# Layer 3 pipeline: counter reads split by PSUM bank between ScalarE and VectorE, side work spread over trips by a running load estimate, and a shared VectorE reciprocal root

A Trainium2 kernel in Tile, reviewed for correctness before it was run.

## The reference

~~~python
import numpy as np
import jax
import jax.numpy as jnp
def _softmax(x, axis=-1):
    return jax.nn.softmax(x, axis=axis)
def _gelu(x):
    return jax.nn.gelu(x, approximate=True)
def _silu(x):
    return jax.nn.silu(x)
def _sigmoid(x):
    return jax.nn.sigmoid(x)
def _layernorm(x, axis=-1, eps=1e-5):
    m = jnp.mean(x, axis=axis, keepdims=True)
    v = jnp.var(x, axis=axis, keepdims=True)
    return (x - m) / jnp.sqrt(v + eps)
def _scatter_add(tgt, idx, src, axis=0):
    return tgt.at[idx].add(src)
def _segment_sum(src, seg, n):
    return jax.ops.segment_sum(src, seg, n)
kernel_name = 'mk_adj_resnorm_d4_adj_64_5ce835'
def setup_inputs(seed: int = 0):
    np.random.seed(seed)
    _w = jnp.asarray
    def _rec_inputs():
        import jax
        import jax.numpy as jnp
        _gk = jax.random.key(seed)
        x = 0.5001 + 0.2887 * jax.random.normal(jax.random.fold_in(_gk, 1), (3327, 64), jnp.float32)
        _w = (1.0 + jnp.arange(3327, dtype=jnp.float32)) ** -0.5
        _w = _w / _w.mean()
        _pij = jnp.clip(0.00480914 * _w[:, None] * _w[None, :], 0.0, 1.0)
        _a = jax.random.uniform(jax.random.fold_in(_gk, 2), (3327, 3327)) < _pij
        _a = jnp.logical_or(_a, jnp.eye(3327, dtype=bool))
        _af = _a.astype(jnp.float32)
        _af = _af * jax.random.uniform(jax.random.fold_in(_gk, 3), (3327, 3327), jnp.float32, 0.05, 1)
        adj = _af
        return x, adj
    x, adj = _rec_inputs()
    def _L0_gnn_setup():
        import jax, jax.numpy as jnp
        import numpy as np
        N = 10000
        DIM = 64
        F_CONST = 1.0
        B_CONST = 0.1
        R_CONST = 0.01
        key = jax.random.key(seed)
        k1, k2 = jax.random.split(key)
        t = jnp.zeros((1,), dtype=jnp.float32)
        x = jax.random.uniform(k1, (N, DIM), dtype=jnp.float32)
        A = jax.random.uniform(k2, (N, N), dtype=jnp.float32)
        return {'t': t, 'x': x, 'A': A}
    _L0_gnn_all = _L0_gnn_setup()
    _L0_gnn_in = {k: v for k, v in _L0_gnn_all.items() if k in ('t', )}
    del _L0_gnn_all
    def _L1_gnn_setup():
        import jax, jax.numpy as jnp
        import numpy as np
        N, D = (1024, 64)
        C = 1.0
        MIN_NORM = 1e-15
        PROJ_EPS = 0.004
        def _artanh(z):
            return jnp.arctanh(jnp.clip(z, -1.0 + 1e-07, 1.0 - 1e-07))
        def _mobius_add(x, y, c):
            x2 = jnp.sum(x * x, -1, keepdims=True)
            y2 = jnp.sum(y * y, -1, keepdims=True)
            xy = jnp.sum(x * y, -1, keepdims=True)
            num = (1.0 + 2.0 * c * xy + c * y2) * x + (1.0 - c * x2) * y
            den = 1.0 + 2.0 * c * xy + c * c * x2 * y2
            return num / jnp.maximum(den, MIN_NORM)
        def _lambda_x(p, c):
            return 2.0 / jnp.maximum(1.0 - c * jnp.sum(p * p, -1, keepdims=True), MIN_NORM)
        def _logmap0(p, c):
            sqrt_c = c ** 0.5
            pn = jnp.maximum(jnp.linalg.norm(p, axis=-1, keepdims=True), MIN_NORM)
            return _artanh(sqrt_c * pn) * p / (sqrt_c * pn)
        def _logmap(p1, p2, c):
            sub = _mobius_add(-p1, p2, c)
            sn = jnp.maximum(jnp.linalg.norm(sub, axis=-1, keepdims=True), MIN_NORM)
            lam = _lambda_x(p1, c)
            sqrt_c = c ** 0.5
            return 2.0 / (sqrt_c * lam) * _artanh(sqrt_c * sn) * sub / sn
        def _expmap(u, p, c):
            sqrt_c = c ** 0.5
            un = jnp.maximum(jnp.linalg.norm(u, axis=-1, keepdims=True), MIN_NORM)
            second = jnp.tanh(sqrt_c * _lambda_x(p, c) * un / 2.0) * u / (sqrt_c * un)
            return _mobius_add(p, second, c)
        def _proj(x, c):
            sqrt_c = c ** 0.5
            n = jnp.maximum(jnp.linalg.norm(x, axis=-1, keepdims=True), MIN_NORM)
            maxnorm = (1.0 - PROJ_EPS) / sqrt_c
            return jnp.where(n > maxnorm, x / n * maxnorm, x)
        key = jax.random.key(seed)
        k1, k2, k3 = jax.random.split(key, 3)
        x = 0.1 * jax.random.normal(k1, (N, D), jnp.float32)
        x = _proj(x, C)
        adj = (jax.random.uniform(k2, (N, N)) < 0.02).astype(jnp.float32)
        att_W = jax.random.normal(k3, (2 * D, 1), jnp.float32) / np.sqrt(2 * D).astype(np.float32)
        att_b = jnp.zeros((1,), jnp.float32)
        return {'x': x, 'adj': adj, 'att_W': att_W, 'att_b': att_b}
    _L1_gnn_all = _L1_gnn_setup()
    _L1_gnn_in = {k: v for k, v in _L1_gnn_all.items() if k in ('att_W', 'att_b', )}
    del _L1_gnn_all
    def _L2_gnn_setup():
        import jax, jax.numpy as jnp
        import numpy as np
        HOP = 2
        N = 16384
        HIDDEN = 64
        key = jax.random.key(seed)
        k1, k2, k3 = jax.random.split(key, 3)
        user_embs = jax.random.normal(k1, (N, HIDDEN), dtype=jnp.float32)
        adj = jax.random.uniform(k2, (N, N), dtype=jnp.float32)
        limit = float(np.sqrt(6.0 / (2 * HIDDEN + HIDDEN)))
        W = jax.random.uniform(k3, (HOP, 2 * HIDDEN, HIDDEN), dtype=jnp.float32, minval=-limit, maxval=limit)
        return {'user_embs': user_embs, 'adj': adj, 'W': W}
    _L2_gnn_all = _L2_gnn_setup()
    _L2_gnn_in = {k: v for k, v in _L2_gnn_all.items() if k in ('W', )}
    del _L2_gnn_all
    def _L3_gnn_setup():
        import jax, jax.numpy as jnp
        import numpy as np
        N, D_IN, D_OUT = (8192, 64, 64)
        MAX_NEIGH = 100
        DECAY = 0.5
        key = jax.random.key(seed)
        k1, k2, k3, k4 = jax.random.split(key, 4)
        stdv = 1.0 / np.sqrt(D_OUT)
        inputs = {'input': jax.random.normal(k1, (N, D_IN), dtype=jnp.float32), 'adj': jax.random.randint(k2, (N, N), 0, 2).astype(jnp.float32), 'weight': jax.random.uniform(k3, (D_IN, D_OUT), minval=-stdv, maxval=stdv, dtype=jnp.float32), 'bias': jax.random.uniform(k4, (D_OUT,), minval=-stdv, maxval=stdv, dtype=jnp.float32)}
        return inputs
    _L3_gnn_all = _L3_gnn_setup()
    _L3_gnn_in = {k: v for k, v in _L3_gnn_all.items() if k in ('weight', 'bias', )}
    del _L3_gnn_all
    return {
        "x": x,
        "adj": adj,
        "L0_gnn_t": _L0_gnn_in["t"],
        "L1_gnn_att_W": _L1_gnn_in["att_W"],
        "L1_gnn_att_b": _L1_gnn_in["att_b"],
        "L2_gnn_W": _L2_gnn_in["W"],
        "L3_gnn_weight": _L3_gnn_in["weight"],
        "L3_gnn_bias": _L3_gnn_in["bias"],
    }
def reference(x, adj, L0_gnn_t, L1_gnn_att_W, L1_gnn_att_b, L2_gnn_W, L3_gnn_weight, L3_gnn_bias):
    import jax
    import jax.numpy as jnp
    def _L0_gnn_ref(t, x, A):
        import jax, jax.numpy as jnp
        import numpy as np
        N = 10000
        DIM = 64
        F_CONST = 1.0
        B_CONST = 0.1
        R_CONST = 0.01
        Ax = A @ x
        outer = R_CONST * jnp.sum(x * Ax, axis=1, keepdims=True)
        return F_CONST - B_CONST * x - outer
    def _L1_gnn_ref(x, adj, att_W, att_b):
        import jax, jax.numpy as jnp
        import numpy as np
        N, D = (1024, 64)
        C = 1.0
        MIN_NORM = 1e-15
        PROJ_EPS = 0.004
        def _artanh(z):
            return jnp.arctanh(jnp.clip(z, -1.0 + 1e-07, 1.0 - 1e-07))
        def _mobius_add(x, y, c):
            x2 = jnp.sum(x * x, -1, keepdims=True)
            y2 = jnp.sum(y * y, -1, keepdims=True)
            xy = jnp.sum(x * y, -1, keepdims=True)
            num = (1.0 + 2.0 * c * xy + c * y2) * x + (1.0 - c * x2) * y
            den = 1.0 + 2.0 * c * xy + c * c * x2 * y2
            return num / jnp.maximum(den, MIN_NORM)
        def _lambda_x(p, c):
            return 2.0 / jnp.maximum(1.0 - c * jnp.sum(p * p, -1, keepdims=True), MIN_NORM)
        def _logmap0(p, c):
            sqrt_c = c ** 0.5
            pn = jnp.maximum(jnp.linalg.norm(p, axis=-1, keepdims=True), MIN_NORM)
            return _artanh(sqrt_c * pn) * p / (sqrt_c * pn)
        def _logmap(p1, p2, c):
            sub = _mobius_add(-p1, p2, c)
            sn = jnp.maximum(jnp.linalg.norm(sub, axis=-1, keepdims=True), MIN_NORM)
            lam = _lambda_x(p1, c)
            sqrt_c = c ** 0.5
            return 2.0 / (sqrt_c * lam) * _artanh(sqrt_c * sn) * sub / sn
        def _expmap(u, p, c):
            sqrt_c = c ** 0.5
            un = jnp.maximum(jnp.linalg.norm(u, axis=-1, keepdims=True), MIN_NORM)
            second = jnp.tanh(sqrt_c * _lambda_x(p, c) * un / 2.0) * u / (sqrt_c * un)
            return _mobius_add(p, second, c)
        def _proj(x, c):
            sqrt_c = c ** 0.5
            n = jnp.maximum(jnp.linalg.norm(x, axis=-1, keepdims=True), MIN_NORM)
            maxnorm = (1.0 - PROJ_EPS) / sqrt_c
            return jnp.where(n > maxnorm, x / n * maxnorm, x)
        x_tan = _logmap0(x, C)
        left = x_tan @ att_W[:D] + att_b
        right = x_tan @ att_W[D:]
        adj_att = jax.nn.sigmoid(left + right.T) * adj
        x_local = _logmap(x[:, None, :], x[None, :, :], C)
        support_t = jnp.einsum('ij,ijd->id', adj_att, x_local)
        return _proj(_expmap(x, support_t, C), C)
    def _L2_gnn_ref(user_embs, adj, W):
        import jax, jax.numpy as jnp
        import numpy as np
        HOP = 2
        N = 16384
        HIDDEN = 64
        x = user_embs
        for k in range(HOP):
            agg = adj @ x
            x = jnp.tanh(jnp.concatenate([agg, x], axis=1) @ W[k])
        return x
    def _L3_gnn_ref(input, adj, weight, bias):
        import jax, jax.numpy as jnp
        import numpy as np
        N, D_IN, D_OUT = (8192, 64, 64)
        MAX_NEIGH = 100
        DECAY = 0.5
        support = input @ weight
        mask = (adj != 0).astype(support.dtype)
        rank = jnp.cumsum(mask, axis=1)
        deg = rank[:, -1:]
        k = jnp.minimum(deg, float(MAX_NEIGH))
        pos = rank - (deg - k)
        w = mask * jnp.where(pos > 0, DECAY ** (k - pos), 0.0)
        out = w @ support + bias
        return out
    x = _layernorm(x + _L0_gnn_ref(L0_gnn_t, x, adj), axis=-1)
    x = _layernorm(x + _L1_gnn_ref(x, adj, L1_gnn_att_W, L1_gnn_att_b), axis=-1)
    x = _layernorm(x + _L2_gnn_ref(x, adj, L2_gnn_W), axis=-1)
    x = _layernorm(x + _L3_gnn_ref(x, adj, L3_gnn_weight, L3_gnn_bias), axis=-1)
    return x
~~~

## The kernel before

This version passed the check below.

Parts that the change does not touch are left out, as marked.

~~~python
from contextlib import ExitStack
import numpy as np
import concourse.bass as bass
import concourse.tile as tile
from concourse import mybir
from concourse.masks import make_identity
from concourse._compat import with_exitstack
F32 = mybir.dt.float32
BF16 = mybir.dt.bfloat16
I16 = mybir.dt.int16
I32 = mybir.dt.int32
AF = mybir.ActivationFunctionType
ALU = mybir.AluOpType
AX = mybir.AxisListType
PSUM = bass.MemoryType.PSUM
P = 128
N = 3327
NB = 26
NP = NB * P
D = 64
CW = 416
HALF = NP // 2
NBH = NB // 2
def slot(jb):
    return 2 * (jb % NBH) + jb // NBH
CPH = HALF // CW
QW = NP // 4
CPQ = QW // CW
EARLY = 4
LATE = 3
UNDER_WAY = 4
MORE = 1
CLAMP = 127.0
FIRST_T = 8
BATCH_T = 2
MASKS = 6
LOADS = 4
LN_EPS = 1e-5
MIN_NORM = 1e-15
ATANH_MAX = float(np.float32(1.0 - 1e-7))
MAX_NORM = 1.0 - 0.004
MIN_DIST2 = 1e-7
MAX_EXP = 43.0
NEAR_VAR = 0.05
MIN_VAR = 1e-6
LOG_NORM = float(np.arctanh(np.float64(ATANH_MAX)))
CUBIC_LEAD = -0.4082944518361063
CUBIC_ROOT = -1.39229596292
CUBIC_SHIFT = 0.0453813261445
CUBIC_PLUS = 2 * CUBIC_ROOT - 1
CUBIC_REST = 1.75705840270866
NEIGH = 100
GROUP = 7
LEAD = 3
AHEAD = 5
STEP = float(2**7)
ROOT_BITS = float(0x5F375A86)
ROOT_FACTOR = -0.0263671875
# ... lines 59 to 70 left out
):
    nc = tc.nc
    const = ctx.enter_context(tc.tile_pool(name="const", bufs=1))
    small = ctx.enter_context(tc.tile_pool(name="small", bufs=2))
    xpool = ctx.enter_context(tc.tile_pool(name="xpool", bufs=2))
    early = ctx.enter_context(tc.tile_pool(name="early", bufs=1))
    dram = ctx.enter_context(tc.tile_pool(name="dram", bufs=1, space=bass.MemoryType.DRAM))
    x0 = xpool.tile([P, NB, D], F32, tag="x", name="x0")
# ... lines 79 to 82 left out
    ident = const.tile([P, P], F32, name="ident")
    make_identity(nc, ident)
    lj = const.tile([P, NB, D], F32, name="lj")
# ... lines 86 to 94 left out
    ones = const.tile([P, 1], F32, name="ones")
    nc.vector.memset(ones, 1.0)
    attw_dg = const.tile([P, 4], F32, name="attw_dg")
    nc.vector.memset(attw_dg, 0.0)
    attb_sb = const.tile([P, 1], F32, name="attb_sb")
# ... lines 100 to 106 left out
    warm = const.tile([P, 1], F32, name="warm_r")
    nc.scalar.activation(warm, ones, AF.Sqrt)
    kept = {}
    for jb in range(NB - 1, NB - EARLY - 1, -1):
        kept[jb] = early.tile([P, NP], F32, name=f"kept_{jb}")
# ... lines 112 to 115 left out
    w2_dg = const.tile([P, 4, P], F32, name="w2_dg")
    both_m = const.tile([P, 2 * P], F32, name="both_m")
    w3_dg = both_m[:, P:]
    b3_sb = const.tile([P, 1], F32, name="b3_sb")
# ... lines 120 to 122 left out
    attw_sb = const.tile([D, 2], F32, name="attw_sb")
# ... lines 124 to 132 left out
    real = const.tile([P, NB], F32, name="real")
# ... lines 134 to 138 left out
    tri = const.tile([P, P], BF16, name="tri")
# ... lines 140 to 156 left out
    center2 = const.tile([P, D], F32, name="center2")
    nc.vector.tensor_tensor(center2, center[:, :D], center[:, D:], ALU.add)
    all_m = const.tile([P, P + 2], F32, name="all_m")
# ... lines 160 to 164 left out
    but_last = const.tile([P, 2], F32, name="but_last")
# ... lines 166 to 168 left out
    def block(pool, jb, **kw):
        at = pool.tile([P, NP], F32, **kw)
# ... lines 171 to 176 left out
    def stat(tag):
        return small.tile([P, NB], F32, tag=tag, name=tag)
    def dot(nat, a, b, tag):
        prod = nat.tile([P, NB, D], F32, tag="prod", name=f"prod_{tag}")
# ... lines 181 to 186 left out
        return r
    def rsqrt(v, tag, w=NB):
        r0 = stat(f"{tag}_r0")[:, :w]
        nc.scalar.activation(r0, v, AF.Sqrt)
# ... lines 191 to 206 left out
    def to_columns(ps, src, width, dst, name):
        for g in range(0, NB, 4):
            n = min(4, NB - g)
            pt = ps.tile([P, 4 * P], F32, tag="pt", name=f"pt_{name}_{g}")
# ... lines 211 to 216 left out
    def stack_columns(ps, src, dst, name):
        pairs = by_half(src)
        for g in range(0, NBH, 4):
            n = min(4, NBH - g)
            pt = ps.tile([P, 4 * P], F32, tag="pt", name=f"pt_{name}_{g}")
# ... lines 222 to 229 left out
    def to_rows(ps, src, width, name):
        per = 512 // width
        for g, n in ((0, 7), (7, 6), (13, 7), (20, 6)):
            pt = ps.tile([P, per, width], F32, tag="pr", name=f"pr_{name}_{g}")
# ... lines 234 to 240 left out
    def centred_weights(ps):
        pw = ps.tile([P, P], F32, name="pw_3")
# ... lines 243 to 245 left out
    def layers(ctx, x2, x3, begun_here, kept, ready, ahead_ctx, strm):
        cols = x2.rearrange("p n d -> p (n d)")
        carry = ctx.enter_context(tc.tile_pool(name="carry", bufs=1, reuse_waits="tile"))
        upto = carry.tile([P, 64], BF16, name="upto")
        nc.gpsimd.memset(upto[:, :32], 1.0)
        nc.gpsimd.memset(upto[:, 32:], 0.0)
        tb = carry.tile([P, 2, CW], BF16, name="tb")
        over = carry.tile([P, NP], BF16, name="over")
        t_rows = dram.tile([NB + 1, NP], BF16, name="t_rows")
        more_ctx = ExitStack()
        tm = more_ctx.enter_context(
            tc.tile_pool(name="tmask", bufs=1, reuse_waits="tile")
        ).tile([P, NP], BF16, name="tm")
        more = more_ctx.enter_context(tc.tile_pool(name="more", bufs=MORE, reuse_waits="tile"))
# ... lines 260 to 266 left out
        def load():
            if to_load:
                q = to_load.pop(0)
                h, jb = steps[q]
                ahead[q] = l3w.tile([P, HALF], F32, tag="ah", bufs=LOADS, name=f"ah_{h}_{jb}")
# ... lines 272 to 274 left out
        resident = {}
        def both_masks(jb, at):
            nc.vector.tensor_scalar(at, blocks[jb], 0.0, None, ALU.not_equal)
            resident[jb] = at
# ... lines 279 to 284 left out
        def masks(q):
            h, jb = steps[q]
            mask[q] = l3m.tile([P, HALF], BF16, tag="mask", name=f"mask_{h}_{jb}")
# ... lines 288 to 292 left out
        def turned_by_squares(src, dst):
            Q = 32
# ... lines 295 to 304 left out
        def to_stack(ps, src, dst, g, n, copy, name):
            pt = ps.tile([P, 4 * P], F32, tag="pt", name=f"pt_{name}_{g}")
# ... lines 307 to 312 left out
        def node_products(ps, hT, w, g, n, name):
            pt = ps.tile([P, 4, 2, D], F32, tag="pn", name=f"pn_{name}_{g}")
# ... lines 315 to 322 left out
        l3c = ctx.enter_context(
            tc.tile_pool(name="l3c", bufs=1, space=PSUM, side="right", reuse_waits="tile")
        )
        banks = [l3c.tile([P, 2, 512], F32, name=f"cnt_{c}") for c in range(2)]
# ... lines 327 to 348 left out
        def t_counts():
            while t_made:
                jb, h, m = t_made.pop(0)
                for c in range(CPH):
                    nc.tensor.matmul(
                        t_ps[h][c * 32 : (c + 1) * 32, :], upto[:, 31 - jb : 63 - jb],
                        m[:, c * CW : (c + 1) * CW], start=(h, c) not in t_begun,
                        stop=len(t_done) == NB, skip_group_check=True,
                    )
                    t_begun.add((h, c))
        def t_out():
            for h in range(2):
                nc.vector.tensor_scalar(tb[:, h], t_ps[h], CLAMP, None, ALU.min)
            for c in range(CPH):
                nc.gpsimd.dma_start(
                    by_chunk(t_rows)[c], tb[c * 32 : c * 32 + NB + 1]
                )
        def first_masks():
            firsts = by_chunk(adjT.rearrange("(b p) i -> p b i", p=P)[0])
            m0 = l3m.tile([P, HALF], BF16, tag="mask", name="m0").bitcast(F32)
            m0 = m0.rearrange("p (h k) -> p h k", h=2)
            nc.gpsimd.memset(m0, 0.0)
            for c in range(CPH):
                nc.gpsimd.dma_start(m0[c * 32 : c * 32 + NB], firsts[c])
            return m0
        def first_weights(m0):
            nc.vector.tensor_scalar(m0, m0, 0.0, (NEIGH + 1) * STEP, ALU.not_equal, ALU.mult)
            nc.vector.scalar_tensor_tensor(m0, tb, -STEP, m0, op0=ALU.mult, op1=ALU.add)
            nc.vector.tensor_scalar(tb.bitcast(I16), m0, 0.0, None, ALU.max)
        with tc.tile_pool(
            name="l2p", bufs=2 if begun_here else 1, space=PSUM, reuse_waits="tile"
        ) as l2p:
            t_ps += [
                l2p.tile([P, 512], F32, bufs=1, tag=f"t{h}", name=f"t_{h}")[:, :CW]
                for h in range(2)
            ]
            for k in range(2):
# ... lines 386 to 388 left out
                def turned(i):
                    to_stack(l2p, x2, hT, *groups[i], nc.scalar.copy, "x2")
                groups = fours if k else threes
                def top(i, copy=nc.vector.tensor_copy):
                    g, n = groups[i]
                    pn = node_products(l2p, hT, w2_dg[:, 2 * k, :], g, n, f"l2_{k}")
                    copy(by_half(hw)[:, g : g + n], pn)
                def bottom(c):
                    nc.tensor.matmul(
                        acc[c], w2_dg[:, 2 * k + 1, :], hT[:, c * CW : (c + 1) * CW],
                        start=c not in begun, stop=False, skip_group_check=True,
                    )
                    begun.add(c)
                def add(c, jb, last=False):
                    for h in range(2):
                        o = h * HALF + c * CW
                        nc.tensor.matmul(
                            acc[c][h * D : (h + 1) * D, :], hw[:, slot(jb), :],
                            blocks[jb][:, o : o + CW], start=c not in begun, stop=last,
                            skip_group_check=True,
                        )
# ... lines 410 to 439 left out
                if k == 0 and not begun_here:
# ... lines 441 to 456 left out
                    warm_t = small.tile([P, 1], F32, tag="warm", name="warm_t")
# ... lines 458 to 474 left out
                for i, jb in enumerate(order):
# ... lines 476 to 494 left out
                    if k == 0 and begun_here:
                        if i == 8:
                            for c in range(CPH):
                                bottom(c)
                            warm_t = small.tile([P, 1], F32, tag="warm", name="warm_t")
# ... lines 500 to 513 left out
                for c in range(CPH):
                    chunk_end(c)
                last = sorted(list(seen)[-UNDER_WAY - MORE :], key=lambda jb: jb not in held)
                ready = {jb: seen[jb] for jb in last}
                hT = nxt
        def count(c, q):
            for e in range(2):
                of = slice((2 * c + e) * CW, (2 * c + e + 1) * CW)
                nc.tensor.matmul(
                    cnt[c][:, e, :], tri, mask[q][:, of], start=True, stop=True,
                    skip_group_check=True,
                )
        def read(c, q, vector):
            if q >= len(steps):
                return
            h, jb = steps[q]
            w = l3w.tile(
                [P, 2, CW], BF16, tag=f"w{c}", bufs=LEAD + GROUP + 2, name=f"w_{h}_{jb}_{c}"
            )
            if vector:
                nc.vector.tensor_scalar(w.bitcast(I16), cnt[c], 0.0, None, ALU.max)
            else:
                nc.scalar.activation(w.bitcast(I16), cnt[c], AF.Relu)
            ws[q, c] = w
        def advance(c, q):
            if q + 1 >= len(steps):
                return
            count(c, q + 1)
        def rsqrt_of(v, w):
            nc.vector.tensor_scalar(v, v, 1.0 / D, LN_EPS, ALU.mult, ALU.add)
            return rsqrt(v, "ln", w)
        def spread(v, n):
            return v.unsqueeze(2).to_broadcast([P, n, D])
        ahead_ctx.close()
        more_ctx.close()
        l3m = ctx.enter_context(tc.tile_pool(name="l3m", bufs=MASKS, reuse_waits="tile"))
        m0 = first_masks()
        here = list(resident)
        rest = [jb for jb in range(NB) if jb not in resident]
        rest.sort(key=lambda jb: next(i for i, g in enumerate((10, 7, 4, 0)) if jb % NBH >= g))
        for h in range(2):
            n = len(here) - (5 if h == 0 else 0)
            mixed = here[:-n]
            late_here = here[-n:]
            for i, jb in enumerate(rest):
                mixed.append(jb)
                while late_here and (i + 1) * n >= (n - len(late_here) + 1) * len(rest):
                    mixed.append(late_here.pop(0))
            steps += [(h, jb) for jb in mixed]
        for q, (h, jb) in enumerate(steps):
            if jb in resident:
                mask[q] = resident[jb][:, h * HALF : (h + 1) * HALF]
        to_load += [q for q in range(len(steps)) if q not in mask]
        to_mask = list(to_load)
        consumed = list(to_load)
        l3n = ctx.enter_context(tc.tile_pool(name="l3n", bufs=1, reuse_waits="tile"))
        hid = l3n.tile([P, NB, D], F32, name="hid")
        sq = l3n.tile([P, NB, D], F32, name="sq")
        var = stat("l_var")
        s12 = l3n.tile([P, NB, 2, D], BF16, name="s12")
        s3 = l3n.tile([P, NB, D], BF16, name="s3")
        rr = sq
        l3w = ctx.enter_context(tc.tile_pool(name="l3w", bufs=2, reuse_waits="tile"))
        sf = l3n.tile([P, 2, P], BF16, name="sf")
# ... lines 578 to 580 left out
        y_all, e_all, p_all = (l3n.tile([P, NB], F32, name=f"root_{k}") for k in "yep")
        parts = ((10, 3), (7, 3), (4, 3), (0, 4))
        A, B, C, E = range(4)
# ... lines 584 to 592 left out
        def finish(l3t, i):
            g, n = parts[i]
            pt = l3t.tile([P, 4, 2 * P], F32, tag="both", name=f"both_{i}")
            for k in range(n):
                nc.tensor.matmul(
                    pt[:, k, :], nxt[:, (g + k) * P : (g + k + 1) * P], both_m,
                    start=True, stop=True,
                )
            both[i] = [
# ... lines 602 to 605 left out
        def sums(i):
            nc.vector.tensor_reduce(var[:, slots(i)], sq[:, slots(i)], axis=AX.X, op=ALU.add)
        def roots(sl):
            v, y, t, p = (t[:, sl] for t in (var, y_all, e_all, p_all))
            tt, stt = nc.vector.tensor_tensor, nc.vector.scalar_tensor_tensor
            nc.vector.tensor_scalar(v, v, LN_EPS, None, ALU.add)
# ... lines 612 to 621 left out
        def scaled(i, src, dst):
            n = parts[i][1]
            r = halves(y_all[:, slots(i)].unsqueeze(2).to_broadcast([P, 2 * n, D]))
            nc.vector.scalar_tensor_tensor(
                halves(dst[:, slots(i)]), src, ROOT_FACTOR, r, op0=ALU.mult, op1=ALU.mult
            )
        def factor(i):
            scaled(i, both[i][1], rr)
        def x3_of(i):
            scaled(i, both[i][0], x3)
        def x3_later(i):
            scaled(i, halves(x3[:, slots(i)]), x3)
        def hid_out(i):
            nc.scalar.copy(halves(x3[:, slots(i)]), both[i][0])
        def first_part(i):
            nc.scalar.copy(s12[:, slots(i), 0, :], rr[:, slots(i)])
        def rest_of(i):
            sl = slots(i)
            nc.vector.tensor_tensor(rr[:, sl], rr[:, sl], s12[:, sl, 0, :], ALU.subtract)
        def other_parts(i):
            sl = slots(i)
            nc.scalar.copy(s12[:, sl, 1, :], rr[:, sl])
            nc.gpsimd.tensor_tensor(s3[:, sl], rr[:, sl], s12[:, sl, 1, :], ALU.subtract)
        with tc.tile_pool(name="l3t", bufs=2, space=PSUM, reuse_waits="tile") as l3t:
            chunk_end(3)
            with_x2(3)
            chunk_end(2)
            with_x2(2)
            masks(to_mask.pop(0))
            finish(l3t, A)
            squares(A)
# ... lines 653 to 660 left out
            sums(B)
            first_part(A)
            count(0, 0)
            read(0, 0, False)
            rest_of(A)
            chunk_end(0)
            roots(slots(B))
            with_x2(0)
            other_parts(A)
            finish(l3t, C)
            count(1, 0)
# ... lines 672 to 674 left out
            read(1, 0, False)
            sums(C)
            first_part(B)
            finish(l3t, E)
            rest_of(B)
            hid_out(C)
            squares(E)
            advance(0, 0)
            masks(to_mask.pop(0))
            masks(to_mask.pop(0))
            sums(E)
            read(0, 1, False)
            advance(1, 0)
            roots(slice(0, 2 * sum(parts[C])))
            read(1, 1, False)
            advance(0, 1)
            read(0, 2, False)
            advance(1, 1)
            read(1, 2, False)
# ... lines 694 to 697 left out
        l3a = ctx.enter_context(
            tc.tile_pool(name="l3a", bufs=2, space=PSUM, reuse_waits="tile")
        )
        acc, later = {}, []
        def acc_tile(name):
            return l3a.tile([P, 2, 512], F32, tag="acc", name=name)
        def products(q, c):
# ... lines 705 to 708 left out
            def high(q, c):
                for e in range(2):
                    nc.tensor.matmul(
                        acc[h, c][:, e, :], s12[:, slot(jb)].rearrange("p t d -> p (t d)"),
                        ws[q, c][:, e, :], start=first, stop=last,
                    )
            if c and q % NB == NB - 4:
                first_products(h)
            later.append((q, c))
            if not last:
                high(q, c)
            if last or c and len(later) == 2 * GROUP:
                for ql, cl in later:
                    if last and cl != c:
                        continue
                    for e in range(2):
                        nc.tensor.matmul(
                            acc[h, cl][e * D : (e + 1) * D, e, :], s3[:, slot(steps[ql][1]), :],
                            ws[ql, cl][:, e, :], start=False, stop=False,
                        )
                later[:] = [ql for ql in later if last and ql[1] > c]
                if last:
                    high(q, c)
        def first_rows():
            for cg in range(CPH):
                e = cg % 2
                for h in range(2):
                    at = slice(cg * 32 + h * NBH, cg * 32 + (h + 1) * NBH)
                    yield lambda at=at, h=h, e=e: (
                        nc.sync.dma_start(
                            sf[at, 0, :], s12[:1, h::2].rearrange("p n t d -> p n (t d)")
                        ),
                        nc.sync.dma_start(sf[at, 1, e * D : (e + 1) * D], s3[:1, h::2]),
                    )
        def first_products(h):
            for part in range(2):
                for cg in range(CPH):
                    of = slice(cg * 32, (cg + 1) * 32)
                    nc.tensor.matmul(
                        acc[h, cg // 2][:, cg % 2, :], sf[of, part], tb[of, h],
                        start=False, stop=False,
                    )
        def sums_out(h):
            accT = cols
            to = [
                accT[:, 2 * c * CW : 2 * (c + 1) * CW].rearrange("p (e k) -> p e k", e=2)
                for c in range(2)
            ]
            nc.scalar.activation(to[0], acc[h, 0], AF.Identity, bias=b3_sb)
            nc.vector.tensor_scalar(to[1], acc[h, 1], b3_sb, None, ALU.add)
            return accT
        def by_node(accT, pr, s):
            for b in range(s.start, s.stop):
                nc.tensor.matmul(
                    pr[:, b - s.start, :], accT[:, b * P : (b + 1) * P], center2,
                    start=True, stop=True,
                )
        def places(tile):
            return tile.rearrange("p e k -> p (e k)")[:, : NBH * D].rearrange(
                "p (n d) -> p n d", d=D
            )
        def in_half(h):
            return (by_half(t)[:, :, h] for t in (x3, hid, sq))
        def store(queue, h, hh, s):
            o = h * HALF
            last = min(s.stop, (N - o) // P)
            queue.dma_start(
                out[o + s.start * P : o + last * P].rearrange("(c p) d -> p c d", p=P),
                hh[:, s.start : last],
            )
            return last < s.stop
        def half_out(h, accT):
            pr = places(acc_tile(f"pr_o_{h}"))
            xh, hh, sh = in_half(h)
            v = small.tile([P, NBH], F32, tag="v_out", name=f"v_out_{h}")
            by_node(accT, pr, slice(0, 6))
            yield
            by_node(accT, pr[:, 6:], slice(6, NBH))
            yield
            parts = (slice(0, 8), slice(8, NBH))
            for s in parts:
                nc.vector.tensor_tensor(hh[:, s], pr[:, s], xh[:, s], ALU.add)
                nc.scalar.activation(sh[:, s], hh[:, s], AF.Square)
            yield
            for s in parts:
                nc.vector.tensor_reduce(v[:, s], sh[:, s], axis=AX.X, op=ALU.add)
            yield
            r = rsqrt_of(v, NBH)
            yield
            for s in parts:
                nc.vector.tensor_tensor(
                    hh[:, s], hh[:, s], spread(r[:, s], s.stop - s.start), ALU.mult
                )
                store(nc.sync, h, hh, s)
                yield
        def last_out(h, accT):
            xh, hh, sh = in_half(h)
            v = small.tile([P, NBH], F32, tag="v_out", name=f"v_out_{h}")
            parts = (slice(0, 6), slice(6, 10), slice(10, NBH))
            prs = [places(t) for t in (*banks, acc_tile(f"pr_o_{h}"))]
            for pr, s in zip(prs, parts):
                by_node(accT, pr, s)
            def added(k):
                s = parts[k]
                nc.vector.tensor_tensor(hh[:, s], prs[k][:, : s.stop - s.start], xh[:, s], ALU.add)
                nc.scalar.activation(sh[:, s], hh[:, s], AF.Square)
            def summed(k):
                s = parts[k]
# ... lines 817 to 823 left out
            r0, r = (small.tile([P, NBH], F32, tag=f"last_{k}", name=f"last_{k}") for k in range(2))
            nc.vector.tensor_scalar(v, v, 1.0 / D, LN_EPS, ALU.mult, ALU.add)
            nc.scalar.activation(r0, v, AF.Sqrt)
            nc.vector.reciprocal(r0, r0)
            nc.vector.tensor_tensor(r, v, r0, ALU.mult)
            nc.vector.tensor_tensor(r, r, r0, ALU.mult)
            nc.vector.scalar_tensor_tensor(r, r, -3.0, r0, op0=ALU.add, op1=ALU.mult)
            rows = N - h * HALF - (NBH - 1) * P
            for s, queue in zip(parts[::-1], (nc.sync, nc.scalar, nc.sync)):
                nc.vector.scalar_tensor_tensor(
                    hh[:, s], hh[:, s], -0.5, spread(r[:, s], s.stop - s.start),
                    op0=ALU.mult, op1=ALU.mult,
                )
                if s.stop == NBH:
                    nc.scalar.dma_start(out[N - rows :], hh[:rows, NBH - 1])
                store(queue, h, hh, s)
        def firsts_weighted():
            nonlocal m0
            first_weights(m0)
            m0 = None
        first_out = None
        with_step = [
            lambda: other_parts(B), lambda: first_part(C), lambda: rest_of(C),
            lambda: other_parts(C), lambda: first_part(E), lambda: rest_of(E),
            lambda: other_parts(E), lambda: x3_later(C), lambda: x3_later(E), firsts_weighted,
            *first_rows(),
        ]
        products(0, 0)
        advance(1, 2)
        products(0, 1)
        for q in range(LEAD, len(steps) + LEAD + 1):
            turn = q == NB + LEAD
            while consumed and consumed[0] <= q:
                consumed.pop(0)
            at_work = len(consumed) - len(to_mask) + (m0 is not None)
            one_more = bool(to_mask) and at_work < MASKS
            read(0, q, False)
            if turn:
                first_out = half_out(0, sums_out(0))
            read(1, q, q % 2 == 1 or not one_more)
            if with_step:
                with_step.pop(0)()
            if one_more:
                masks(to_mask.pop(0))
            p = q - LEAD if q < NB + LEAD else q - LEAD - 1
            for c in range(2):
                if p and not turn:
                    products(p, c)
                if q < len(steps):
                    advance(c, q)
                if turn:
                    next(first_out)
            if first_out is not None and not turn:
                next(first_out, None)
        last_out(1, sums_out(1))
    with tc.tile_pool(name="l1", bufs=1) as l1:
        def l1_stat(name):
            return l1.tile([P, NB], F32, name=name)
# ... lines 882 to 888 left out
        vq = l1.tile([P, 3, NB], F32, name="vq")
        rq = l1.tile([P, 2, NB], F32, name="rq")
        r2 = l1.tile([P, 2, NB], F32, name="r2")
        flag = l1.tile([1, 1], I32, name="flag")
        xc = xpool.tile([P, NB, D], F32, tag="x", name="xc")
        vec, sca = nc.vector.tensor_tensor, nc.vector.tensor_scalar
        stt = nc.vector.scalar_tensor_tensor
        with tc.tile_pool(name="l1a", bufs=1) as l1a, tc.tile_pool(
            name="l1ap", bufs=1, space=PSUM
        ) as l1ap:
            v = l1a.tile([P, NB], F32, name="v")
            sums = l1a.tile([P, NB], F32, name="sums")
            sq = l1a.tile([P, NB, D], F32, name="sq_c")
            xT = l1a.tile([P, HALF], F32, name="xT_0")
            idle = l1ap.tile([P, 4 * P], F32, name="idle")
            for _ in range(3):
                nc.tensor.matmul(idle, ident, center_4, start=True, stop=True)
            pw = l1ap.tile([P, 4], F32, name="pw")
            attw_c = l1a.tile([P, 4], F32, name="attw_c")
# ... lines 908 to 920 left out
            pr = l1ap.tile([P, NBH, 2, 2], F32, name="pr")
            turned = []
            for i, g in enumerate(range(0, NBH, 4)):
                n = min(4, NBH - g)
                pt = l1ap.tile([P, 4 * P], F32, tag="pt", bufs=4, name=f"pt_x_{g}")
# ... lines 926 to 944 left out
            lows = small.tile([P, 1], F32, tag="lows", name="lows")
            nc.vector.tensor_reduce(lows, low, axis=AX.X, op=ALU.add)
            root = l1a.tile([P, 2, NB], F32, name="root")
            n_low = l1ap.tile([1, 1], F32, name="n_low")
# ... lines 949 to 964 left out
            t = l1a.tile([P, 2, NB], F32, name="t")
# ... lines 966 to 981 left out
        def near_sphere(mT, ljT_0, xm, sq_e, t_e, rows_63):
            with tc.tile_pool(name="n1", bufs=1, reuse_waits="tile") as n1, tc.tile_pool(
                name="n1w", bufs=2, reuse_waits="tile"
            ) as n1w, tc.tile_pool(
                name="n1c", bufs=1, space=PSUM, reuse_waits="tile"
            ) as n1c, ExitStack() as pairs:
                first_ps = ExitStack()
                n1p = first_ps.enter_context(
                    tc.tile_pool(name="n1p", bufs=1, space=PSUM, reuse_waits="tile")
                )
                ljT = [ljT_0, n1.tile([P, HALF], F32, name="ljT_1")]
                ri = mT.rearrange("p (n d) -> p n d", d=D)
                riT = n1.tile([P, HALF], F32, name="riT")
                n1r = pairs.enter_context(
                    tc.tile_pool(name="n1r", bufs=4, side="right", reuse_waits="tile")
                )
                n1l = pairs.enter_context(
                    tc.tile_pool(name="n1l", bufs=1, side="right", reuse_waits="tile")
                )
                lb = n1l.tile([P, NP], F32, name="lb")
                lfT = n1.tile([NB, P], F32, name="lfT")
                lf_rows = dram.tile([NB, P], F32, name="lf_rows")
                xv = n1.tile([P, NB, D], F32, name="xv")
                lbh = lb.rearrange("p (h k) -> p h k", h=2)
                TW = [P, 2, CW]
# ... lines 1007 to 1012 left out
                def load(cp, jb):
# ... lines 1014 to 1016 left out
                    at = n1r.tile([P, 2, 2 * CW], F32, tag="at", name=f"at1_{cp}_{jb}")
# ... lines 1018 to 1023 left out
                def attention(pair):
# ... lines 1025 to 1028 left out
                    sg = n1w.tile([P, 2, 2 * CW], F32, tag="sg", bufs=4, name=f"sg_{pair}")
# ... lines 1030 to 1046 left out
                def products(t):
# ... lines 1048 to 1052 left out
                    pq = n1q.tile([P, 2, 512], F32, tag="pq", name=f"pq_{t}")[:, :, :CW]
# ... lines 1054 to 1060 left out
                def linear(t):
# ... lines 1062 to 1064 left out
                    a_s[t] = n1w.tile(TW, F32, tag="a", bufs=3, name=f"a_{t}")
# ... lines 1066 to 1069 left out
                def gather(t):
                    cp, jb, ci = tiles[t]
                    w = n1w.tile(TW, F32, tag="v", name=f"v_{t}")
# ... lines 1073 to 1076 left out
                    if jb == orders[cp][0]:
                        accs[cp, ci] = n1c.tile(
# ... lines 1079 to 1128 left out
                def turn(pt, b, n):
# ... lines 1130 to 1134 left out
                    return riT[:, b * P : (b + n) * P], pt[:, : n * P]
                def made(pt, make, b, n, at_once=True):
                    dst, src = make(pt, b, n)
                    def copy(to=nc.scalar.copy):
                        to(dst, src)
                        if make is right and b < 9:
# ... lines 1141 to 1157 left out
                def bank(which, make, b, n):
                    pt = n1c.tile([P, 4 * P], F32, tag=f"acc{which}", name=f"prep_{make.__name__}_{b}")
                    return made(pt, make, b, n)
                def alone(make, b, n):
                    pt = n1p.tile([P, 4 * P], F32, name=f"first_{make.__name__}_{b}")
# ... lines 1163 to 1168 left out
                ):
# ... lines 1170 to 1190 left out
                    after = n1.tile([P, 1], F32, name="after")
# ... lines 1192 to 1211 left out
                    n1q = pairs.enter_context(
                        tc.tile_pool(name="n1q", bufs=3, space=PSUM, reuse_waits="tile")
                    )
                    few = n1c.tile([P, 4 * P], F32, tag="acc1", name="prep_few")
# ... lines 1216 to 1220 left out
                    fours_of = n1q.tile([P, 2, 512], F32, tag="pq", name="prep_fours")
# ... lines 1222 to 1236 left out
                    for t in range(len(tiles)):
# ... lines 1238 to 1260 left out
                        if t == len(tiles) - 3:
                            pq = n1q.tile([P, 2, 512], F32, tag="pq", name="pq_early")
# ... lines 1263 to 1279 left out
        def near_end(mT, ljT, xm, sq_e, t_e, rows_63, x2):
            mul, add, sub = ALU.mult, ALU.add, ALU.subtract
            with tc.tile_pool(name="l1e", bufs=1) as l1e, tc.tile_pool(
                name="l1w", bufs=4, space=PSUM
            ) as l1w, tc.tile_pool(name="l1t", bufs=1, space=PSUM) as l1t, tc.tile_pool(
                name="l1m", bufs=3, space=PSUM
            ) as l1m:
                sqm = l1e.tile([P, 14, D], F32, name="sq_m")
                def st(tag):
                    return l1e.tile([P, NB], F32, name=f"e_{tag}")
# ... lines 1290 to 1317 left out
                def m_and_t(g, n):
                    pm = l1m.tile([P, 3, P + 2], F32, tag="pm", name=f"pm_{g}")[:, :n]
# ... lines 1320 to 1335 left out
                pe = l1t.tile([P, NBH, 2], F32, name="pe")
# ... lines 1337 to 1350 left out
                def in_bank(name):
                    return l1w.tile([P, 4 * P], F32, tag="w", name=name)
# ... lines 1353 to 1389 left out
                all_mT, w_m, w_x = (
                    l1e.tile([P, P], F32, name=name) for name in ("all_mT", "w_m", "w_x")
# ... lines 1392 to 1489 left out
        def any_norm(m, x1):
            keep((NB - 3, NB - 4))
            vec(x1, xc, bc(s), ALU.mult)
            with tc.tile_pool(name="g0", bufs=1) as g0:
# ... lines 1494 to 1513 left out
            with tc.tile_pool(name="g1", bufs=1) as gp:
                wl_neg = gp.tile([D, P], F32, name="wl_neg")
                nc.vector.memset(wl_neg, -1.0)
                sca(wl_neg, wl_neg, attw_sb[:, 0:1], None, ALU.mult)
                mT = gp.tile([D + 1, NP], F32, name="mTg")
                xv = gp.tile([P, NB, D + 1], F32, name="xvg")
                nrb = gp.tile([P, NB], F32, name="nrb")
                xrT = gp.tile([D + 2, NP], F32, name="xrT")
                xdT = gp.tile([D + 2, NP], F32, name="xdT")
                xeT = gp.tile([D + 2, NP], F32, name="xeT")
                lneg = gp.tile([P, NP], F32, name="lneg")
                a3 = aa.unsqueeze(2)
                with tc.tile_pool(name="g1a", bufs=1) as ga_, tc.tile_pool(
                    name="g1ap", bufs=2, space=PSUM
                ) as gap:
                    for k, (scale, dst) in enumerate(((1.0, xrT), (-2.0, xdT), (-2.0, xeT))):
                        aug = ga_.tile([P, NB, D + 2], F32, tag="aug", bufs=1, name=f"aug{k}")
# ... lines 1531 to 1537 left out
                    xtan = ga_.tile([P, NB, D], F32, name="xtan")
                    nc.vector.tensor_tensor(xtan, x1, bc(lpn), ALU.mult)
                    xtT = ga_.tile([D, NP], F32, name="xtT")
                    to_columns(gap, xtan, D, xtT, "xt")
                    for c in range(NP // CW):
                        pl = gap.tile([P, CW], F32, tag="pl", name=f"plg_{c}")
# ... lines 1544 to 1547 left out
                    pr = gap.tile([P, NB], F32, tag="prj", name="prj")
# ... lines 1549 to 1554 left out
                with tc.tile_pool(name="g1w", bufs=1) as gw, tc.tile_pool(
                    name="g1acc", bufs=1, space=PSUM
                ) as gacc, tc.tile_pool(name="g1p", bufs=2, space=PSUM) as gpp:
                    for q in range(NP // CW):
                        of = slice(q * CW, (q + 1) * CW)
                        acc = gacc.tile([D + 1, CW], F32, tag="acc", name=f"accg_{q}")
                        for jb in range(NB):
                            k = f"{q}_{jb}"
                            at = gw.tile([P, CW], F32, tag="at", bufs=2, name=f"atg_{k}")
                            nc.sync.dma_start(at, adjT[jb * P : (jb + 1) * P, of])
                            den = gpp.tile([P, CW], F32, tag="den", name=f"den_{k}")
                            dist = gpp.tile([P, CW], F32, tag="dist", name=f"dist_{k}")
# ... lines 1567 to 1569 left out
                            sg = gw.tile([P, CW], F32, tag="sg", name=f"sgg_{k}")
# ... lines 1571 to 1579 left out
                            dm = gw.tile([P, CW], F32, tag="dm", name=f"dm_{k}")
# ... lines 1581 to 1583 left out
                            pq = gw.tile([P, CW], F32, tag="pq", name=f"pqg_{k}")
                            stt(pq, dist, MIN_DIST2, dm, op0=ALU.max, op1=ALU.mult)
                            y0 = gw.tile([P, CW], F32, tag="y0", name=f"y0_{k}")
                            act(y0, pq, AF.Ln)
                            act(y0, y0, AF.Exp, scale=-0.5)
                            z = gw.tile([P, CW], F32, tag="z", name=f"z_{k}")
# ... lines 1590 to 1592 left out
                            st = gw.tile([P, CW], F32, tag="st", name=f"st_{k}")
# ... lines 1594 to 1597 left out
                            lp = gw.tile([P, CW], F32, tag="lp", name=f"lp_{k}")
# ... lines 1599 to 1602 left out
                            v = gw.tile([P, CW], F32, tag="v", name=f"vg_{k}")
# ... lines 1604 to 1608 left out
                with tc.tile_pool(name="g1t", bufs=2, space=PSUM) as gt:
# ... lines 1610 to 1612 left out
        def any_end(m, x1, x2):
            with tc.tile_pool(name="l1e", bufs=1) as l1e:
# ... lines 1615 to 1620 left out
                u = l1e.tile([P, NB, D], F32, name="u")
                tmp = l1e.tile([P, NB, D], F32, name="tmp")
# ... lines 1623 to 1656 left out
        def blocks_ahead(arm):
            ahead_ctx = arm.enter_context(ExitStack())
            late = ahead_ctx.enter_context(
                tc.tile_pool(name="late", bufs=1, side="right", reuse_waits="tile")
            )
            strm = ahead_ctx.enter_context(
                tc.tile_pool(name="strm", bufs=UNDER_WAY, side="right", reuse_waits="tile")
# ... lines 1664 to 1666 left out
            at = {jb: late.tile([P, NP], F32, name=f"kept_{jb}") for jb in range(first, first + LATE)}
# ... lines 1668 to 1673 left out
        x2 = xpool.tile([P, NB, D], F32, tag="x", name="x2")
        n_below = nc.values_load(flag[0:1, 0:1])
        with tc.If(n_below == 0) as norms:
            with ExitStack() as arm:
                with tc.tile_pool(name="n1m", bufs=1) as n1m:
                    mT = n1m.tile([P, HALF], F32, name="mT")
                    ljT_0 = n1m.tile([P, HALF], F32, name="ljT_0")
                    sq_e = n1m.tile([P, 12, D], F32, name="sq_e")
                    t_e = n1m.tile([P, 12], F32, name="t_e")
                    rows_63 = n1m.tile([P, 1], F32, name="rows_63")
# ... lines 1684 to 1688 left out
        with norms.Else():
            with ExitStack() as arm:
                x1 = xc
                with tc.tile_pool(name="g1m", bufs=1) as g1m:
                    m = g1m.tile([P, NB, D + 1], F32, name="m")
                    any_norm(m, x1)
                    layer_3_constants()
                    with tc.tile_pool(name="g3", bufs=1, space=PSUM) as g3:
# ... lines 1697 to 1700 left out
def kernel(x, adj, L0_gnn_t, L1_gnn_att_W, L1_gnn_att_b, L2_gnn_W, L3_gnn_weight, L3_gnn_bias):
# ... lines 1702 to 1717 left out
    args = [
        nc.dram_tensor(name, a.shape, mybir.dt.from_np(a.dtype), kind="ExternalInput").ap()
        for name, a in arrays.items()
    ]
    args.append(nc.dram_tensor("out_0", (N, D), F32, kind="ExternalOutput").ap())
# ... lines 1723 to 1727 left out
~~~

## The change

The change balances VectorE and ScalarE in the last layer. In the loop, each counter read is split into two one-bank reads, and a running estimate of each engine's load decides who takes the trip's last one. The weights of the blocks' first rows become a three-step generator, which runs with the two late `x3` scalings in trips where VectorE has room. Once the weights are done, the copies into `sf` go out together on the GpSimd queue. The first half's final norm uses the existing bit-trick root on VectorE instead of ScalarE's Sqrt.

~~~diff
--- before.py
+++ after.py
@@ -372,10 +372,13 @@
                 nc.gpsimd.dma_start(m0[c * 32 : c * 32 + NB], firsts[c])
             return m0
         def first_weights(m0):
             nc.vector.tensor_scalar(m0, m0, 0.0, (NEIGH + 1) * STEP, ALU.not_equal, ALU.mult)
+            yield
             nc.vector.scalar_tensor_tensor(m0, tb, -STEP, m0, op0=ALU.mult, op1=ALU.add)
+            yield
             nc.vector.tensor_scalar(tb.bitcast(I16), m0, 0.0, None, ALU.max)
+            yield
         with tc.tile_pool(
             name="l2p", bufs=2 if begun_here else 1, space=PSUM, reuse_waits="tile"
         ) as l2p:
             t_ps += [
@@ -529,20 +532,22 @@
             h, jb = steps[q]
             w = l3w.tile(
                 [P, 2, CW], BF16, tag=f"w{c}", bufs=LEAD + GROUP + 2, name=f"w_{h}_{jb}_{c}"
             )
-            if vector:
-                nc.vector.tensor_scalar(w.bitcast(I16), cnt[c], 0.0, None, ALU.max)
-            else:
+            ws[q, c] = w
+            if vector is None:
                 nc.scalar.activation(w.bitcast(I16), cnt[c], AF.Relu)
-            ws[q, c] = w
+                return
+            for e in range(2):
+                to, of = w[:, e].bitcast(I16), cnt[c][:, e]
+                if vector[e]:
+                    nc.vector.tensor_scalar(to, of, 0.0, None, ALU.max)
+                else:
+                    nc.scalar.activation(to, of, AF.Relu)
         def advance(c, q):
             if q + 1 >= len(steps):
                 return
             count(c, q + 1)
-        def rsqrt_of(v, w):
-            nc.vector.tensor_scalar(v, v, 1.0 / D, LN_EPS, ALU.mult, ALU.add)
-            return rsqrt(v, "ln", w)
         def spread(v, n):
             return v.unsqueeze(2).to_broadcast([P, n, D])
         ahead_ctx.close()
         more_ctx.close()
@@ -605,11 +610,14 @@
             nc.scalar.activation(halves(sq[:, slots(i)]), both[i][0], AF.Square, scale=0.125)
         def sums(i):
             nc.vector.tensor_reduce(var[:, slots(i)], sq[:, slots(i)], axis=AX.X, op=ALU.add)
         def roots(sl):
-            v, y, t, p = (t[:, sl] for t in (var, y_all, e_all, p_all))
+            v = var[:, sl]
+            nc.vector.tensor_scalar(v, v, LN_EPS, None, ALU.add)
+            roots_of(v, sl)
+        def roots_of(v, sl):
+            y, t, p = (t[:, sl] for t in (y_all, e_all, p_all))
             tt, stt = nc.vector.tensor_tensor, nc.vector.scalar_tensor_tensor
-            nc.vector.tensor_scalar(v, v, LN_EPS, None, ALU.add)
             nc.vector.tensor_scalar(
                 y.bitcast(I32), v.bitcast(I32), -0.5, ROOT_BITS, ALU.mult, ALU.add
             )
             tt(t, v, y, ALU.mult)
@@ -660,9 +668,9 @@
             x3_of(A)
             sums(B)
             first_part(A)
             count(0, 0)
-            read(0, 0, False)
+            read(0, 0, None)
             rest_of(A)
             chunk_end(0)
             roots(slots(B))
             with_x2(0)
@@ -671,9 +679,9 @@
             count(1, 0)
             squares(C)
             factor(B)
             x3_of(B)
-            read(1, 0, False)
+            read(1, 0, None)
             sums(C)
             first_part(B)
             finish(l3t, E)
             rest_of(B)
@@ -682,16 +690,16 @@
             advance(0, 0)
             masks(to_mask.pop(0))
             masks(to_mask.pop(0))
             sums(E)
-            read(0, 1, False)
+            read(0, 1, None)
             advance(1, 0)
             roots(slice(0, 2 * sum(parts[C])))
-            read(1, 1, False)
+            read(1, 1, None)
             advance(0, 1)
-            read(0, 2, False)
+            read(0, 2, None)
             advance(1, 1)
-            read(1, 2, False)
+            read(1, 2, None)
             factor(C)
             factor(E)
             hid_out(E)
             advance(0, 2)
@@ -733,14 +741,12 @@
             for cg in range(CPH):
                 e = cg % 2
                 for h in range(2):
                     at = slice(cg * 32 + h * NBH, cg * 32 + (h + 1) * NBH)
-                    yield lambda at=at, h=h, e=e: (
-                        nc.sync.dma_start(
-                            sf[at, 0, :], s12[:1, h::2].rearrange("p n t d -> p n (t d)")
-                        ),
-                        nc.sync.dma_start(sf[at, 1, e * D : (e + 1) * D], s3[:1, h::2]),
+                    nc.gpsimd.dma_start(
+                        sf[at, 0, :], s12[:1, h::2].rearrange("p n t d -> p n (t d)")
                     )
+                    nc.gpsimd.dma_start(sf[at, 1, e * D : (e + 1) * D], s3[:1, h::2])
         def first_products(h):
             for part in range(2):
                 for cg in range(CPH):
                     of = slice(cg * 32, (cg + 1) * 32)
@@ -792,13 +798,15 @@
             yield
             for s in parts:
                 nc.vector.tensor_reduce(v[:, s], sh[:, s], axis=AX.X, op=ALU.add)
             yield
-            r = rsqrt_of(v, NBH)
+            nc.vector.tensor_scalar(v, v, 1.0 / D, LN_EPS, ALU.mult, ALU.add)
+            roots_of(v, slice(0, NBH))
             yield
             for s in parts:
-                nc.vector.tensor_tensor(
-                    hh[:, s], hh[:, s], spread(r[:, s], s.stop - s.start), ALU.mult
+                nc.vector.scalar_tensor_tensor(
+                    hh[:, s], hh[:, s], ROOT_FACTOR, spread(y_all[:, s], s.stop - s.start),
+                    op0=ALU.mult, op1=ALU.mult,
                 )
                 store(nc.sync, h, hh, s)
                 yield
         def last_out(h, accT):
@@ -836,36 +844,51 @@
                 )
                 if s.stop == NBH:
                     nc.scalar.dma_start(out[N - rows :], hh[:rows, NBH - 1])
                 store(queue, h, hh, s)
-        def firsts_weighted():
-            nonlocal m0
-            first_weights(m0)
-            m0 = None
         first_out = None
+        weighted = first_weights(m0)
         with_step = [
-            lambda: other_parts(B), lambda: first_part(C), lambda: rest_of(C),
-            lambda: other_parts(C), lambda: first_part(E), lambda: rest_of(E),
-            lambda: other_parts(E), lambda: x3_later(C), lambda: x3_later(E), firsts_weighted,
-            *first_rows(),
+            (lambda: other_parts(B), 0.0, 0.5), (lambda: first_part(C), 0.0, 0.5),
+            (lambda: rest_of(C), 0.6, 0.0), (lambda: other_parts(C), 0.0, 0.5),
+            (lambda: first_part(E), 0.0, 0.6), (lambda: rest_of(E), 0.7, 0.0),
+            (lambda: other_parts(E), 0.0, 0.6),
         ]
+        at_leisure = [
+            (lambda: next(weighted), 0.6), (lambda: next(weighted), 1.05),
+            (lambda: next(weighted), 0.6), (lambda: x3_later(C), 0.6), (lambda: x3_later(E), 0.7),
+        ]
+        loads = {True: 0.0, False: 0.0}
         products(0, 0)
         advance(1, 2)
         products(0, 1)
         for q in range(LEAD, len(steps) + LEAD + 1):
             turn = q == NB + LEAD
             while consumed and consumed[0] <= q:
                 consumed.pop(0)
-            at_work = len(consumed) - len(to_mask) + (m0 is not None)
+            at_work = len(consumed) - len(to_mask) + (len(at_leisure) > 2)
             one_more = bool(to_mask) and at_work < MASKS
-            read(0, q, False)
+            extra, d, a = with_step.pop(0) if with_step else (None, 0.0, 0.0)
+            if first_out is not None:
+                d, a = d + 0.5, a + 0.2
+            loads[True] = max(0.0, loads[True] - 1.8) + 0.53 + d + 1.04 * one_more
+            loads[False] = max(0.0, loads[False] - 1.8) + 1.04 + a
+            last_read = loads[True] < loads[False]
+            loads[last_read] += 0.53
+            read(0, q, (False, True))
             if turn:
                 first_out = half_out(0, sums_out(0))
-            read(1, q, q % 2 == 1 or not one_more)
-            if with_step:
-                with_step.pop(0)()
+            read(1, q, (False, last_read))
+            if extra is not None:
+                extra()
             if one_more:
                 masks(to_mask.pop(0))
+            if not with_step and at_leisure and loads[True] + at_leisure[0][1] < 2.0:
+                late, d = at_leisure.pop(0)
+                late()
+                loads[True] += d
+                if len(at_leisure) == 2:
+                    first_rows()
             p = q - LEAD if q < NB + LEAD else q - LEAD - 1
             for c in range(2):
                 if p and not turn:
                     products(p, c)
~~~

## The check

The check is the build for the chip, then a run in the instruction-level simulator with its race detector on. The run must end, and the outputs must be finite and agree with the reference within bounds. The ways it can end:

A. it passes
B. a data race: two accesses to the same memory (SBUF, PSUM or DRAM) that nothing orders, a PSUM bank conflict among them
C. a semaphore race: a wait that different increments can meet, or an increment or clear that is not ordered with a wait and can change what the wait sees
D. deadlock or hang: instructions wait on each other for ever, whether the build finds the cycle, the simulator stops, or the run times out
E. NaN or inf turns up in an output or on the way
F. wrong values: finite, but they differ from the reference by more than the check allows
G. a read of memory that was never written or still holds another tile's data, or an access out of bounds
H. the build refuses the kernel: no space, an operand or instruction that the hardware rules do not allow, or a check of the builder such as low-precision accumulation
I. the chip stops the program with an error

## The review, before the run

**Highest risk: work that now runs under a condition.** Before the change, `with_step` popped one entry on every trip, so `x3_later(C)`, `x3_later(E)`, `firsts_weighted` and the eight `first_rows` entries always ran. Now they run only when `loads[True] + at_leisure[0][1] < 2.0`. Nothing drains the list afterwards, so the gate has to open for every cost: 0.6, 1.05, 0.6, 0.6, 0.7.

The smallest value `loads[True]` can have at the test follows from the update:
- Before the last read is assigned, VectorE holds at least 0.53 and ScalarE at least 1.04.
- If VectorE is below ScalarE, `last_read` is true and VectorE gains 0.53. It then stands at 1.06 or more.
- Otherwise VectorE is already at or above ScalarE, so at 1.04 or more.

The floor is therefore 1.04. The first entry can pass in a trip without a mask: 1.06 + 0.6 = 1.66. The second entry costs 1.05, and 1.04 + 1.05 = 2.09, or 2.11 on the usual path. Both exceed 2.0. Later trips do not help, because `max(0.0, ...)` stops at zero and the constants are added on every trip, including those past `len(steps)`. After the turn `d` only grows. The list stops with at least four entries left.

**What is then missing.**
- The second and third `weighted` steps never run, so `tb` keeps the clamped counts from `t_out` instead of weights.
- `len(at_leisure) == 2` is never reached, so `first_rows()` is never called and `sf` receives no rows. `first_products` still runs, at `q % NB == NB - 4`. The old code filled only 26 of every 32 rows and half the columns of part 1, yet read all 32 rows. So `sf` must be cleared in the omitted lines beside its allocation. The product is then zero times finite counts, and the first row of every block drops out of the sum.
- `x3_later(C)` and `x3_later(E)` never run. `hid_out` left unnormalised `hid` in `x3` for slots 0 to 13 of 26. `half_out` and `last_out` add that as the residual, so 14 of 26 blocks get a residual scaled by the row's standard deviation. The final norm does not cancel this, because the layer's own term comes from the correctly scaled `rr`.

All of this is finite, written memory.

**Slots of `mask`.** `at_work` counts `m0` while `len(at_leisure) > 2`, here for the whole loop. That leaves five of six slots for loaded masks. One is consumed per trip at most and one can be added per trip, so `count(c, q + 1)` still finds its mask. No slot deadlock follows.

**Split reads.** `cnt[c]` spans two banks, and `cnt[c][:, e]` is one bank of it. ScalarE takes e = 0, and e = 1 goes to either engine, so the two engines do not share a bank within one read. Their writes to `w[:, e]` are disjoint. The next `count` on that bank follows in program order, and Tile orders it by access. The 12 slots per `w` tag are unchanged.

**Root in `half_out`.** `v / D + LN_EPS` is the same quantity that `roots` prepares, since `Square` with scale 0.125 already divides by 64. `y_all[:, 0:13]` matches `v`'s 13 columns, and `ROOT_FACTOR` is applied as in `scaled`. It overwrites columns that `x3_later` needs, which is safe only if those calls come first.

**DMA queue.** Source and destination in `first_rows` are both BF16 with unchanged shapes, so issuing from GpSimd is legal. The function no longer yields, so the plain call would execute its body.

**Other Python checks.** `with_step` still has its seven split steps in the old order and trips. No visible use of `rsqrt_of` or `firsts_weighted` remains.

**Least trusted place:** the `at_leisure` gate with its 1.05 entry.

Chances: A 3%, B 1%, C 0.5%, D 2%, E 1.5%, F 87%, G 3.5%, H 1%, I 0.5%.

Forecast: F

## The result

The version gave wrong values.

~~~text
output 0 (3327, 64): relative error 8.982e-02 (under 2e-2 is asked for); farthest at (344, 8): -0.9984481930732727 for 0.5308870077133179
~~~

## Why

**The fault.** Five pieces of required work sit in `at_leisure`. The only line that takes an entry off it is guarded by `if not with_step and at_leisure and loads[True] + at_leisure[0][1] < 2.0:`. Nothing empties the list after the loop. All of this is Python that runs while the kernel is built, so an entry that is never popped emits no instruction.

**The arithmetic.** After a trip's two update lines `loads[True]` is at least 0.53 and `loads[False]` at least 1.04, because `max(0.0, ...)` cannot go below zero.
- If `last_read` is true, VectorE gains 0.53 and stands at 1.06 or more.
- If it is false, VectorE was already at or above ScalarE, so at 1.04 or more.

The second entry costs 1.05. The sum is at least 1.04 + 1.05 = 2.09, which is never below 2.0. The list cannot get past that entry in any trip, whether or not the first entry gets out.

**What is never emitted.**
- The second and third steps of `first_weights` are missing, so `tb` keeps the clamped counts from `t_out`.
- `len(at_leisure) == 2` is never reached, so `first_rows()` is not called and `sf` does not receive the blocks' first rows. `first_products` still multiplies `sf` by `tb`. The output is finite, which fits an `sf` cleared beforehand and an added term of zero.
- `x3_later(C)` and `x3_later(E)` are missing. Parts C and E are `(4, 3)` and `(0, 4)`, that is slots 0 to 13, where `hid_out` left unnormalised values in `x3`. `half_out` and `last_out` add these as the residual.

**The message.** Row 344 is 2 × 128 + 88, so block 2. Block 2 has slot 4, which is in part E, so its residual is unscaled. The row may also have lost a neighbour that is the first row of a block; layer 3 gives a row's last neighbours the largest weights. The finite relative error of 8.982e-02 fits both losses.

**Smallest repair (not run).** No repair is shown. Dropping the load test, so that the guard reads `if not with_step and at_leisure:`, pops one entry per trip.
- The seven entries of `with_step` go at q = 3 to 9, and the test follows the pop.
- The three weight steps then fall at q = 9, 10 and 11, with `first_rows()` at 11.
- The two scalings fall at q = 12 and 13.
- `first_products(0)` comes from `products(22, 1)` at q = 25, and `half_out` starts at the turn, q = 29. Everything is in time, including the scalings' use of `y_all` before `half_out` overwrites its first 13 columns.

Raising the threshold alone is weaker. In a trip that also makes a mask `loads[True]` is at least 0.53 + 1.04 = 1.57, so with any threshold up to 2.62 the 1.05 entry would have to wait for a trip without one, and the guard itself sets no latest trip for it.

**Not involved, as far as reading shows.** The instructions issued by the split `read`, `roots_of` in `half_out` and the move to the GpSimd queue do not decide whether the list empties.

**Not settled.** The run does not separate the missing first rows from the unscaled residual, nor show how much each adds. It does not confirm the other edits numerically, since these errors could cover a smaller one. Whether the first entry was popped is also open, and does not matter.

## On a chip

The same harm would be expected on a chip: the missing instructions are absent from the program itself, so the outputs would be wrong there too. This rests on the code; no run on a chip is shown.

## The review in hindsight

The review forecast F and named the cause. What decided it was taking the smallest value `loads[True]` can have at the test and comparing it with each cost in `at_leisure`: "The floor is therefore 1.04", then "1.04 + 1.05 = 2.09". That closes the question for every trip without simulating the loop. The review also followed the absence to its consumers, `tb`, `sf` and `x3`, and concluded that each still holds finite, written data (for `sf` by inference from the old code, since its clearing is not printed), which separates F from E and G.

It counted 14 of 26 blocks with an unscaled residual; the reported row 344 lies in one of them. It did not work out by which trip the deferred work must be emitted (q = 25 for `first_products(0)`, q = 30 for the `x3` that `half_out` reads). The forecast did not need that, but any repair does.

## What to carry to other kernels

When required work moves from a fixed schedule to one that runs only under a budget, compute the smallest value the budget test can take and compare it with every cost in the queue; one entry that can never fit blocks all behind it. Check that something empties the queue, and that each entry is emitted before the code that consumes its result. Work left out at build time can raise no error when its buffers already hold finite data: here it showed only as wrong values.
